# First-layer expert weights staged in three buffers, filled by DMAs from the scalar queue instead of vector-engine copies

A Trainium2 kernel in raw Bass, reviewed for correctness before it was run.

## The reference

~~~python
import numpy as np
import jax
import jax.numpy as jnp
def _softmax(x, axis=-1):
    return jax.nn.softmax(x, axis=axis)
def _gelu(x):
    return jax.nn.gelu(x, approximate=True)
def _silu(x):
    return jax.nn.silu(x)
def _sigmoid(x):
    return jax.nn.sigmoid(x)
def _layernorm(x, axis=-1, eps=1e-05):
    m = jnp.mean(x, axis=axis, keepdims=True)
    v = jnp.var(x, axis=axis, keepdims=True)
    return (x - m) / jnp.sqrt(v + eps)
def _scatter_add(tgt, idx, src, axis=0):
    return tgt.at[idx].add(src)
def _segment_sum(src, seg, n):
    return jax.ops.segment_sum(src, seg, n)
kernel_name = 'mk_adaln_ffn_d1_seqx_r4_291817'
def setup_inputs(seed: int=0):
    np.random.seed(seed)
    _w = jnp.asarray
    def _rec_inputs():
        import jax
        import jax.numpy as jnp
        _rk = jax.random.key(seed)
        x = 7.22e-05 + 1 * jax.random.normal(jax.random.fold_in(_rk, 1), (2, 1024, 256), jnp.float32)
        _lenS = 1024 - jax.random.randint(jax.random.fold_in(_rk, 7), (2,), 0, max(1, 1024 // 4) + 1, jnp.int32)
        _lenS2 = 1024 - jax.random.randint(jax.random.fold_in(_rk, 8), (2,), 0, max(1, 1024 // 4) + 1, jnp.int32)
        cond_8 = jax.random.uniform(jax.random.fold_in(_rk, 11), (2, 8), jnp.float32, 0.0, 0.999837)
        return (x, cond_8)
    x, cond_8 = _rec_inputs()
    def _L0_cond_setup():
        import jax, jax.numpy as jnp
        import numpy as np
        key = jax.random.key(seed)
        k1, k2, k3, k4, k5 = jax.random.split(key, 5)
        B, N, T, O, G = (32, 64, 256, 256, 8)
        x = jax.random.normal(k1, (B, N, T), dtype=jnp.float32)
        y = jax.random.uniform(k2, (B, G), dtype=jnp.float32)
        weight = jax.random.normal(k3, (G, O, T), dtype=jnp.float32) * (1.0 / np.sqrt(T))
        mask = jax.random.uniform(k4, (O, T), dtype=jnp.float32)
        bias = jax.random.normal(k5, (O,), dtype=jnp.float32)
        return {'x': x, 'y': y, 'weight': weight, 'mask': mask, 'bias': bias}
    _L0_cond_all = _L0_cond_setup()
    _L0_cond_in = {k: v for k, v in _L0_cond_all.items() if k in ('weight', 'mask', 'bias')}
    del _L0_cond_all
    def _L0_ffn_setup():
        import jax, jax.numpy as jnp
        import numpy as np
        B, S, D, H, E = (4, 512, 256, 1024, 8)
        key = jax.random.key(seed)
        ks = jax.random.split(key, 8)
        s_d = 1.0 / np.sqrt(D)
        s_h = 1.0 / np.sqrt(H)
        return {'x': jax.random.normal(ks[0], (B, S, D), dtype=jnp.float32), 'gate_w': jax.random.uniform(ks[1], (E, D), jnp.float32, -s_d, s_d), 'gate_b': jax.random.uniform(ks[2], (E,), jnp.float32, -s_d, s_d), 'w1': jax.random.uniform(ks[3], (E, H, D), jnp.float32, -s_d, s_d), 'b1': jax.random.uniform(ks[4], (E, H), jnp.float32, -s_d, s_d), 'w2': jax.random.uniform(ks[5], (E, D, H), jnp.float32, -s_h, s_h), 'b2': jax.random.uniform(ks[6], (E, D), jnp.float32, -s_h, s_h)}
    _L0_ffn_all = _L0_ffn_setup()
    _L0_ffn_in = {k: v for k, v in _L0_ffn_all.items() if k in ('gate_w', 'gate_b', 'w1', 'b1', 'w2', 'b2')}
    del _L0_ffn_all
    return {'x': x, 'cond_8': cond_8, 'L0_cond_weight': _L0_cond_in['weight'], 'L0_cond_mask': _L0_cond_in['mask'], 'L0_cond_bias': _L0_cond_in['bias'], 'L0_ffn_gate_w': _L0_ffn_in['gate_w'], 'L0_ffn_gate_b': _L0_ffn_in['gate_b'], 'L0_ffn_w1': _L0_ffn_in['w1'], 'L0_ffn_b1': _L0_ffn_in['b1'], 'L0_ffn_w2': _L0_ffn_in['w2'], 'L0_ffn_b2': _L0_ffn_in['b2']}
def reference(x, cond_8, L0_cond_weight, L0_cond_mask, L0_cond_bias, L0_ffn_gate_w, L0_ffn_gate_b, L0_ffn_w1, L0_ffn_b1, L0_ffn_w2, L0_ffn_b2):
    import jax
    import jax.numpy as jnp
    def _L0_cond_ref(x, y, weight, mask, bias):
        import jax, jax.numpy as jnp
        import numpy as np
        masked_w = weight * mask[None, :, :]
        w_bot = jnp.einsum('bg,got->bot', y, masked_w)
        return jnp.einsum('bnt,bot->bno', x, w_bot) + bias
    def _L0_ffn_ref(x, gate_w, gate_b, w1, b1, w2, b2):
        import jax, jax.numpy as jnp
        import numpy as np
        B, S, D, H, E = (4, 512, 256, 1024, 8)
        b, s, d = x.shape
        xf = x.reshape(-1, d)
        logits = xf @ gate_w.T + gate_b
        top1 = jnp.argmax(logits, axis=-1)
        out = jnp.zeros_like(xf)
        n_experts = w1.shape[0]
        for e in range(n_experts):
            h = jax.nn.relu(xf @ w1[e].T + b1[e])
            y = h @ w2[e].T + b2[e]
            out = out + jnp.where((top1 == e)[:, None], y, jnp.zeros((), y.dtype))
        return out.reshape(b, s, d)
    x = x + _L0_ffn_ref(_L0_cond_ref(x, cond_8, L0_cond_weight, L0_cond_mask, L0_cond_bias), L0_ffn_gate_w, L0_ffn_gate_b, L0_ffn_w1, L0_ffn_b1, L0_ffn_w2, L0_ffn_b2)
    return x
_drawn_inputs = setup_inputs
def setup_inputs(seed=0):
    import zlib
    import numpy as np
    out = dict(_drawn_inputs(seed))
    spreads = {}
    factors = {'L0_ffn_b1': 4.216, 'L0_ffn_b2': 3.278}
    for name, (base, spread) in spreads.items():
        noise = np.random.default_rng([zlib.crc32(name.encode()), seed]).standard_normal(out[name].shape)
        drawn = base * np.exp(spread * noise) if base else spread * noise
        out[name] = jnp.asarray(drawn.astype(out[name].dtype))
    for name, factor in factors.items():
        out[name] = (out[name] * factor).astype(out[name].dtype)
    return out
~~~

## The kernel before

This version passed the check below.

Parts that the change does not touch are left out, as marked.

~~~python
from contextlib import ExitStack
import concourse.bass as bass
from concourse import mybir
ALU = mybir.AluOpType
ACT = mybir.ActivationFunctionType
AX = mybir.AxisListType
F32 = mybir.dt.float32
F16 = mybir.dt.float16
BF16 = mybir.dt.bfloat16
I32 = mybir.dt.int32
P = 128
B, S, D = 2, 1024, 256
E, H, G = 8, 1024, 8
TOK = B * S
TT = TOK // P
TPB = S // P
KD = D // P
KH = H // P
SLOT_TILES = TOK // P + E - 1
ST = SLOT_TILES + 1
NT = SLOT_TILES + 3
CW = KD * D
CH = 1024
CPL = D * H // P // CH
CPE = 2 * CPL
CHUNKS = E * CPE
AHEAD = 4
POOL_SPLITS = 3
LOADED = 2 * CPE
EARLY = 7
PER_TILE = 2
WSCALE = 64.0
RING = 6
GATHERED = 4
HALF = KH * P // 2
SURE = TOK // P
LOOPS = (SURE - 2) // RING
AFTER = 2 + LOOPS * RING
STORES = ((0, 6), (6, 11), (11, 14), (14, 16))
assert POOL_SPLITS == EARLY - AHEAD
X16_PLACE = LOADED + AHEAD
EP = 32
CG = P // EP
FIRST_STORES = 2
XC = S // CG
def build(nc, x_t, x_rows, cond_y, cond_w, cond_mask, cond_bias, gate_t, gate_b, w_all, b1, b2, out):
    both_rows = nc.dram_tensor("both_rows", [TOK, 2 * D], F32, kind="Internal").ap()
    with ExitStack() as ctx:
        def sb(name, shape, dt=F32):
            return ctx.enter_context(nc.sbuf_tensor(name, shape, dt))
        def sem(name):
            return ctx.enter_context(nc.semaphore(name))
        wsp = sb("wsp", [P, (CHUNKS + AHEAD) * 2 * CH], F16)
        def place32(n):
            return wsp[:, bass.ds(n * 2 * CH, 2 * CH)].bitcast(F32)
        def hi_of(n):
            return wsp[:, bass.ds(n * 2 * CH, CH)]
        def lo_of(n):
            return wsp[:, bass.ds(n * 2 * CH + CH, CH)]
        at = (CHUNKS + AHEAD - 2 * CPE) * 2 * CH
        condw = wsp[:, at:at + CPE * 2 * CH].bitcast(F32).rearrange("p (g n) -> p g n", g=G)
        at += CPE * 2 * CH
        xT = wsp[:, at:at + CPE * 2 * CH].bitcast(F32).rearrange("p (k n) -> p k n", k=KD)
        x16 = wsp[:, X16_PLACE * 2 * CH:(X16_PLACE + 4) * 2 * CH].rearrange("p (a k n) -> p a k n", a=2, k=KD)
        stage = sb("stage", [P, TT * D + 5 * CW])
        xf = stage[:, 0:TT * D].rearrange("p (t n) -> p t n", n=D)
        at = TT * D
        wbot = stage[:, at:at + 2 * CW].rearrange("p (b k n) -> p b k n", b=B, k=KD)
        oh_slot = stage[:, at:at + TT * P // 2].bitcast(BF16).rearrange("p (t n) -> p t n", t=TT)
        at += 2 * CW
        w_t = stage[:, at:at + 2 * CW].bitcast(F16).rearrange("p (b a n) -> p b a n", b=B, a=2)
        at += 2 * CW
        mask = stage[:, at:at + CW]
        w1s = stage[:, 0:2 * CPL * CH].bitcast(F16).rearrange("p (b n) -> p b n", b=2)
        hT = sb("hT", [P, 2, 2, KH * P], F16)
        products = hT[:, :, :, :].rearrange("p b a n -> p (b a n)").bitcast(F32).rearrange("p (r n) -> p r n", n=CW)
        tables = hT[:, :, :, :].rearrange("p b a n -> p (b a n)").bitcast(F32)
        taken = [0]
        def table(words):
            taken[0] += words
            assert taken[0] <= 2 * KH * P
            return tables[:, taken[0] - words:taken[0]]
        logits_t = table(B * XC)
        pick = table(TT * E).rearrange("p (t e) -> p t e", e=E)
        per_tile = table(E * TT)
        upto = table(E * TT).rearrange("p (e t) -> p e t", e=E)
        place = table(E * TT).rearrange("p (e t) -> p e t", e=E)
        sel = table(TT * ST).rearrange("p (t n) -> p t n", n=ST)
        tok_rhs = table(TT * ST).bitcast(BF16).rearrange("p (t n) -> p t n", n=2 * ST)
        past = table(NT * E).rearrange("p (t e) -> p t e", e=E)
        b2_all = sb("b2_all", [P, E, D])
        y_all = sb("y_all", [P, B * G])
# ... lines 93 to 104 left out
        tile_no = sb("tile_no", [P, ST])
        tile_at = sb("tile_at", [P, NT])
        usual_goal = sb("usual_goal", [P, NT])
        tok_tile = sb("tok_tile", [P, TT])
        part_no = sb("part_no", [P, 1])
# ... lines 110 to 123 left out
        tok_of_slot = sb("tok_of_slot", [P, ST], I32)
        tile_e = sb("tile_e", [P, NT])
        goal_f = sb("goal_f", [P, 2, NT])
        same = sb("same", [P, NT])
        packed = sb("packed", [P, 4, ST])
        tile_expert = sb("tile_expert", [P, ST], I32)
        tile_plan = sb("tile_plan", [P, ST], I32)
        tiles_used = sb("tiles_used", [P, 2], I32)
        rows_in = sb("rows_in", [P, RING, 2 * D])
        xg, res = rows_in[:, :, 0:D], rows_in[:, :, D:2 * D]
        xs = sb("xs", [P, 2, 2, D], F16)
        psum = ctx.enter_context(nc.psum_tensor("psum", [P, 8, 512], F32))
        ps_prefix = psum[:, 0, 0:E * TT]
# ... lines 137 to 148 left out
        ld_x = [sem(f"ld_x{n}") for n in range(B)]
        ld_chunk = [sem(f"ld_chunk{n}") for n in range(CPE)]
        landed = sem("landed")
        consts = sem("consts")
# ... lines 153 to 175 left out
        rows_stored = [sem(f"rows_stored{n}") for n in range(len(STORES))]
        hi_ready = sem("hi_ready")
        lo_pool = sem("lo_pool")
        lo_late = sem("lo_late")
        oh_ready = sem("oh_ready")
        rank_ps = sem("rank_ps")
        dve_step = sem("dve_step")
        tok_rhs_ready = sem("tok_rhs_ready")
        tok_ps = sem("tok_ps")
        experts_known = sem("experts_known")
        routed = sem("routed")
        x_in = [sem(f"x_in{n}") for n in range(RING)]
        x_stored = sem("x_stored")
        stored = [sem(f"stored{n}") for n in range(RING)]
        xT_ps = sem("xT_ps")
        xhi_ready = sem("xhi_ready")
        xlo_ready = sem("xlo_ready")
        w1_ready = sem("w1_ready")
        h_ps = sem("h_ps")
        hhi_ready = sem("hhi_ready")
        hlo_ready = sem("hlo_ready")
        y_ps = sem("y_ps")
        y_ready = sem("y_ready")
        N_CONST = 11
        RANKS_AFTER = 3
        HIGH_AFTER = (7, 12)
        def quarter(q):
            return slice(q * TOK // 4, (q + 1) * TOK // 4)
        def late(i, n):
            return not isinstance(i, int) or i >= n
        class Plan:
            def __init__(self, eng, i):
                word = eng.value_load(tile_plan[0:1, bass.ds(i + 1, 1)], min_val=0, max_val=(1 << 18) - 1)
                self.expert, self.next_expert = word & 7, (word >> 3) & 7
                self.goal, self.next_goal = (word >> 6) & 31, (word >> 11) & 31
                self.same, self.next_same = (word >> 16) & 1, (word >> 17) & 1
        def following_plan(eng, i, plan):
            return None if isinstance(i, int) and i == SLOT_TILES - 1 else Plan(eng, i + 1)
        def split_chunks(eng, split, done, goal):
            more = goal - done
            with eng.If(more > 0):
                with eng.Fori(0, more) as m:
                    split(nc.s_assert_within(done + m, 0, CHUNKS - EARLY - 1, skip_runtime_bounds_check_because=
                                             "done + m < goal, which is at most CHUNKS - EARLY"))
            with eng.Else():
                eng.nop()
        def if_used(eng, used, i, work):
            if not isinstance(i, int) or i < SURE:
                work()
            elif i < SLOT_TILES:
                with eng.If(used > i):
                    work()
                with eng.Else():
                    eng.nop()
        def load_used(eng):
            return eng.value_load(tiles_used[0:1, 1:2], min_val=SURE, max_val=SLOT_TILES)
        def slot_tiles(eng, tile, plans=True):
            plan = tile(0, 0, 0, 1, plans and Plan(eng, 0))
            tile(1, 1, 1, 1, plan)
            with eng.Fori(0, LOOPS) as j:
                plan = plans and Plan(eng, RING * j + 2)
                for u in range(RING):
                    plan = tile(RING * j + 2 + u, u % 2, (2 + u) % RING, j + 1 + (2 + u) // RING, plan)
            plan = plans and Plan(eng, AFTER)
            for i in range(AFTER, SLOT_TILES):
                plan = tile(i, i % 2, i % RING, i // RING + 1, plan)
        block = ctx.enter_context(nc.Block())
        @block.sync
        def _(sp):
# ... lines 245 to 251 left out
            def load_chunk(e, q):
                src = w_all[bass.ds(e, 1), :, q * CH:(q + 1) * CH].rearrange("o p n -> (o p) n")
                sp.dma_start(place32(e * CPE + q + AHEAD), src).then_inc(ld_chunk[q], 16)
            def confirm(q, turn):
                sp.wait_ge(ld_chunk[q], 16 * turn)
                sp.sem_inc(landed, 1)
            def store_rows(n):
                t, end = STORES[n]
                sp.wait_ge(rows_ready, end)
                sp.dma_start(both_rows[t * P:end * P, 0:D].rearrange("(t p) d -> p t d", p=P),
                             xf[:, t:end, :]).then_inc(rows_stored[n], 16)
            for q in range(CPE):
                load_chunk(0, q)
            for e in range(1, LOADED // CPE):
                for q in range(CPE):
                    confirm(q, e)
                    load_chunk(e, q)
            for n in range(len(STORES)):
                store_rows(n)
            for q in range(CPE):
                confirm(q, LOADED // CPE)
            sp.wait_ge(x_in[1], 16)
            sp.wait_ge(wbot0_ready, 1)
            sp.wait_ge(wbot1_ready, 1)
            sp.wait_ge(rows_ps, TT)
            for n in range(len(STORES)):
                sp.wait_ge(rows_stored[n], 16)
            load_chunk(LOADED // CPE, 0)
            load_chunk(LOADED // CPE, 1)
            sp.dma_start(b2_all[:, :, :], b2.partition_broadcast(P)).then_inc(ld_b2, 16)
            with sp.Fori(LOADED // CPE, E - 1) as e:
                for q in range(CPE):
                    confirm(q, e + 1)
                    load_chunk(e + (q + 2) // CPE, (q + 2) % CPE)
            for q in range(CPE):
                confirm(q, E)
                if q + 2 < CPE:
                    load_chunk(E - 1, q + 2)
        @block.gpsimd
        def _(pool):
# ... lines 292 to 299 left out
            for n in range(1, 4):
                pool.wait_ge(product_ready, n + 1)
                g.tensor_tensor(acc, products[:, 0, :] if n == 1 else acc, products[:, n, :], ALU.add).then_inc(cond_sum, 1)
                pool.wait_ge(cond_sum, n)
            g.affine_select(out=before[:, :], in_=ones_h[:, :], compare_op=ALU.is_gt, fill=0.0, base=0,
# ... lines 305 to 310 left out
            iota(tile_no[:, :], [[1, ST]])
            iota(tile_at[:, :], [[P, NT]], base=-P)
            iota(tok_tile[:, :], [[1, TT]], base=-TT)
            iota(part_no[:, :], [[0, 1]], cm=1)
            iota(usual_goal[:, :], [[PER_TILE, NT]], base=-2 * PER_TILE)
            g.memset(same[:, :], 0.0).then_inc(consts, 1)
            g.memset(rows_in[:, :, :], 0.0).then_inc(pool_step, 1)
            for q in (0, 1, 3):
# ... lines 319 to 322 left out
            for n in range(POOL_SPLITS):
                pool.wait_ge(hi_ready, n + 1)
                raw = place32(n + AHEAD)
                g.tensor_scalar(raw, raw, WSCALE, 1.0, ALU.mult, ALU.mult).then_inc(raw_scaled, 1)
                pool.wait_ge(raw_scaled, n + 1)
                g.tensor_tensor(lo_of(n), raw, hi_of(n), ALU.subtract).then_inc(lo_pool, 1)
            def token(i):
                return bass.IndirectOffsetOnAxis(ap=tok_of_slot[:, i:i + 1], axis=0)
            def gather(i):
                if i >= RING:
                    pool.wait_ge(stored[i % RING], 16 * (i // RING))
                g.indirect_dma_start(rows_in[:, i % RING, :], None, both_rows, token(i),
                                     bounds_check=TOK - 1, oob_is_err=False).then_inc(x_in[i % RING], 16)
            def scatter(i):
                pool.wait_ge(y_ready, i + 1)
                g.indirect_dma_start(out, token(i), res[:, i % RING, :], None,
                                     bounds_check=TOK - 1, oob_is_err=False).then_inc(stored[i % RING], 16)
            pool.wait_ge(pool_step, 3)
            for n in range(len(STORES)):
# ... lines 342 to 346 left out
            pool.wait_ge(experts_known, 1)
            used = load_used(pool)
            for i in range(SLOT_TILES):
                if_used(pool, used, i + GATHERED, lambda: gather(i + GATHERED))
                if_used(pool, used, i, lambda: scatter(i))
            for i in range(SURE - RING, SLOT_TILES):
                if_used(pool, used, i, lambda: pool.wait_ge(stored[i % RING], 16 * (i // RING + 1)))
        @block.scalar
        def _(act):
# ... lines 356 to 373 left out
            def high(n):
                act.wait_ge(landed, n + 1)
                if n >= AHEAD:
                    act.wait_ge(lo_pool, n - AHEAD + 1)
                a.mul(hi_of(n), place32(n + AHEAD), WSCALE).then_inc(hi_ready, 1)
            act.wait_ge(gate_ps, 1)
            a.copy(gate_w[:, 0, :], ps_gate[0]).then_inc(gate_w_ready, 1)
# ... lines 381 to 398 left out
            def high_late(m):
                act.wait_ge(landed, m + EARLY + 1)
                act.wait_ge(lo_late, m + 1)
                a.mul(hi_of(m + EARLY), place32(m + EARLY + AHEAD), WSCALE).then_inc(hi_ready, 1)
            for n in range(B + len(HIGH_AFTER), EARLY):
                high(n)
            act.wait_ge(experts_known, 1)
            def x_hi(i, b):
                act.wait_ge(xT_ps, i + 1)
                if late(i, 2):
                    act.wait_ge(h_ps, 2 * i - 2)
                for k in range(KD):
                    last = a.activation(xs[:, b, 0, k * P:(k + 1) * P], ps_xT[b][:, k * P:(k + 1) * P], ACT.Identity,
                                        bias=bias_col[:, k:k + 1])
                last.then_inc(xhi_ready, 1)
            def seed_h(i, b, e):
                if late(i, 2):
                    act.wait_ge(hlo_ready, 2 * i - 2)
                a.mul(psum[:, 1 + 2 * b:3 + 2 * b, :].rearrange("p q (c n) -> p (q c) n", n=P),
                      b1_col[:, bass.ds(e * KH, KH)].unsqueeze(2).to_broadcast([P, KH, P]), WSCALE).then_inc(h_seeded, 1)
            def seed_y(i, b, e):
                if late(i, 2):
                    act.wait_ge(y_ready, i - 1)
                a.mul(ps_y[b], b2_all[:, bass.ds(e, 1), :].rearrange("p a n -> p (a n)"),
                      WSCALE * WSCALE).then_inc(y_seeded, 1)
            def h_hi(i, b):
                if late(i, 2):
                    act.wait_ge(y_ps, i - 1)
                for q in range(2):
                    act.wait_ge(h_ps, 2 * i + q + 1)
                    a.activation(hT[:, b, 0, q * HALF:(q + 1) * HALF], ps_h[b][q], ACT.Relu).then_inc(hhi_ready, 1)
            used = load_used(act)
            plan = Plan(act, -1)
            act.wait_ge(ld_b1, 16)
            act.wait_ge(primed, 1)
            seed_h(0, 0, plan.next_expert)
            x_hi(0, 0)
            split_chunks(act, high_late, 0, plan.goal)
            split_chunks(act, high_late, plan.goal, plan.next_goal)
            def tile(i, b, r, turn, plan):
                if_used(act, used, i + 1, lambda: x_hi(i + 1, 1 - b))
                if_used(act, used, i + 2, lambda: split_chunks(act, high_late, plan.goal, plan.next_goal))
                next_plan = following_plan(act, i, plan)
                if_used(act, used, i + 1, lambda: seed_h(i + 1, 1 - b, plan.next_expert))
                if_used(act, used, i, lambda: h_hi(i, b))
                if not late(i, 1):
                    act.wait_ge(ld_b2, 16)
                if_used(act, used, i, lambda: seed_y(i, b, plan.expert))
                return next_plan
            slot_tiles(act, tile)
        @block.vector
        def _(dve):
            v = nc.vector
            step = [0]
            def then(ins):
                ins.then_inc(dve_step, 1)
                step[0] += 1
                dve.wait_ge(dve_step, step[0])
            dve.wait_ge(ld_y, 16)
            acc = wbot[:, 0, :, :].rearrange("p k n -> p (k n)")
            for n in range(G):
                if n % 2 == 0:
                    dve.wait_ge(ld_cw[n // 2], 16)
                if n == 0:
                    then(v.tensor_scalar(acc, condw[:, 0, :], y_all[:, 0:1], None, ALU.mult))
                else:
                    then(v.scalar_tensor_tensor(acc, condw[:, n, :], y_all[:, n:n + 1], acc, ALU.mult, ALU.add))
            dve.wait_ge(ld_mask, 16)
# ... lines 467 to 493 left out
            def low(n):
                dve.wait_ge(hi_ready, n + 1)
                v.scalar_tensor_tensor(lo_of(n), place32(n + AHEAD), WSCALE, hi_of(n),
                                       ALU.mult, ALU.subtract).then_inc(lo_late, 1)
            def low_late(m):
                dve.wait_ge(hi_ready, m + EARLY + 1)
                v.scalar_tensor_tensor(lo_of(m + EARLY), place32(m + EARLY + AHEAD), WSCALE, hi_of(m + EARLY),
                                       ALU.mult, ALU.subtract).then_inc(lo_late, 1)
            def over_e(t):
                return t.unsqueeze(2).to_broadcast([P, TT, E])
# ... lines 504 to 507 left out
            then(v.tensor_reduce(best[:, :], logits, AX.X, ALU.max))
            then(v.tensor_tensor(pick[:, :, :], logits, over_e(best[:, :]), ALU.is_equal))
            then(v.tensor_tensor(pick[:, :, :], pick[:, :, :], e_bc, ALU.mult))
            then(v.tensor_reduce(first[:, :], pick[:, :, :], AX.X, ALU.min))
            v.tensor_tensor(oh[:, :, :].rearrange("p e t -> p t e"), e_bc, over_e(first[:, :]),
                            ALU.is_equal).then_inc(oh_ready, 1)
            dve.wait_ge(rank_ps, 1)
            then(v.tensor_copy(per_tile[:, :], ps_count))
# ... lines 516 to 536 left out
            then(v.tensor_tensor(sel[:, :, :], tile_no[:, :].unsqueeze(1).to_broadcast([P, TT, ST]),
                                 slot_hi[:, :].unsqueeze(2).to_broadcast([P, TT, ST]), ALU.is_equal))
            v.tensor_scalar(tok_rhs[:, :, 0:ST], sel[:, :, :], part_no[:, 0:1], None, ALU.mult)
            v.tensor_tensor(tok_rhs[:, :, ST:2 * ST], sel[:, :, :],
                            tok_tile[:, :].unsqueeze(2).to_broadcast([P, TT, ST]), ALU.mult).then_inc(tok_rhs_ready, 1)
            for t in range(TT):
                v.tensor_scalar(oh_slot[:, t, :], iota_r[:, :], slot_lo[:, t:t + 1], None, ALU.is_equal).then_inc(tok_rhs_ready, 1)
            dve.wait_ge(tok_ps, 1)
            then(v.tensor_copy(tok_f[:, :], ps_tok))
            then(v.scalar_tensor_tensor(tok_sum[:, :], tok_f[:, ST:2 * ST], float(P), tok_f[:, 0:ST], ALU.mult, ALU.add))
            v.tensor_scalar(tok_of_slot[:, :], tok_sum[:, :], float(TOK), None, ALU.add).then_inc(routed, 1)
            then(v.tensor_tensor(past[:, :, :], ends[:, :].unsqueeze(1).to_broadcast([P, NT, E]),
                                 tile_at[:, :].unsqueeze(2).to_broadcast([P, NT, E]), ALU.is_le))
            then(v.tensor_reduce(tile_e[:, :], past[:, :, :], AX.X, ALU.add))
            then(v.tensor_scalar(tile_e[:, :], tile_e[:, :], float(E - 1), None, ALU.min))
            v.tensor_copy(tile_expert[:, :], tile_e[:, 1:1 + ST])
            then(v.tensor_scalar(goal_f[:, 0, :], tile_e[:, :], float(CPE), float(CPE - EARLY), ALU.mult, ALU.add))
            then(v.tensor_tensor(goal_f[:, 0, :], goal_f[:, 0, :], usual_goal[:, :], ALU.max))
            then(v.tensor_scalar(goal_f[:, 1, :], goal_f[:, 0, :], float(CHUNKS - EARLY), 0.0, ALU.min, ALU.max))
            v.tensor_tensor(same[:, 2:NT], tile_e[:, 2:NT], tile_e[:, 0:NT - 2], ALU.is_equal)
            then(v.tensor_scalar(tiles_used[:, 0:1], ends[:, E - 1:E], 1.0, None, ALU.mult))
            v.tensor_scalar(tiles_used[:, 1:2], tiles_used[:, 0:1], 7, None, ALU.logical_shift_right)
            v.scalar_tensor_tensor(packed[:, 0, :], tile_e[:, 1:1 + ST], 8.0, tile_e[:, 0:ST], ALU.mult, ALU.add)
            then(v.scalar_tensor_tensor(packed[:, 1, :], goal_f[:, 1, 2:2 + ST], 32.0, goal_f[:, 1, 1:1 + ST], ALU.mult, ALU.add))
            v.scalar_tensor_tensor(packed[:, 2, :], packed[:, 1, :], 64.0, packed[:, 0, :], ALU.mult, ALU.add)
            then(v.scalar_tensor_tensor(packed[:, 3, :], same[:, 1:1 + ST], 2.0, same[:, 0:ST], ALU.mult, ALU.add))
            then(v.scalar_tensor_tensor(tile_plan[:, :], packed[:, 3, :], 65536.0, packed[:, 2, :], ALU.mult, ALU.add))
            v.nop().then_inc(experts_known, 1)
            dve.wait_ge(experts_known, 1)
            dve.wait_ge(lo_pool, POOL_SPLITS)
            dve.wait_ge(tok_ps, 1)
            def w1_into(b, expert):
                v.tensor_copy(w1s[:, b, :], wsp[:, bass.ds(expert * (CPE * 2 * CH), CPL * 2 * CH)]).then_inc(w1_ready, 1)
            def w1_copy(i, b, plan):
                dve.wait_ge(lo_late, plan.goal + AHEAD)
                if late(i, 2):
                    dve.wait_ge(h_ps, 2 * i - 2)
                    with dve.If(plan.next_same == 0):
                        w1_into(b, plan.next_expert)
                    with dve.Else():
                        dve.wait_ge(w1_ready, i)
                        dve.nop().then_inc(w1_ready, 1)
                else:
                    w1_into(b, plan.next_expert)
            def x_lo(i, b):
                dve.wait_ge(xhi_ready, i + 1)
                for k in range(KD):
                    last = v.scalar_tensor_tensor(xs[:, b, 1, k * P:(k + 1) * P], ps_xT[b][:, k * P:(k + 1) * P],
                                                  bias_col[:, k:k + 1], xs[:, b, 0, k * P:(k + 1) * P],
                                                  ALU.add, ALU.subtract)
                last.then_inc(xlo_ready, 1)
            def h_lo(i, b):
                for q in range(2):
                    dve.wait_ge(hhi_ready, 2 * i + q + 1)
                    v.scalar_tensor_tensor(hT[:, b, 1, q * HALF:(q + 1) * HALF], ps_h[b][q], 0.0,
                                           hT[:, b, 0, q * HALF:(q + 1) * HALF], ALU.max, ALU.subtract).then_inc(hlo_ready, 1)
            def y_out(i, b, r):
                dve.wait_ge(y_ps, i + 1)
                v.scalar_tensor_tensor(res[:, r, :], ps_y[b], 1.0 / (WSCALE * WSCALE), res[:, r, :],
                                       ALU.mult, ALU.add).then_inc(y_ready, 1)
            used = load_used(dve)
            plan = Plan(dve, -1)
            for n in range(FIRST_STORES):
                dve.wait_ge(rows_stored[n], 16)
            with dve.If(plan.next_expert == 0):
                w1_into(0, 0)
            with dve.Else():
                dve.nop()
            low(POOL_SPLITS)
            low(POOL_SPLITS + 1)
            x_lo(0, 0)
            for n in range(POOL_SPLITS + 2, EARLY):
                low(n)
            for n in range(FIRST_STORES, len(STORES)):
                dve.wait_ge(rows_stored[n], 16)
            split_chunks(dve, low_late, 0, plan.goal)
            with dve.If(plan.next_expert > 0):
                w1_copy(0, 0, plan)
            with dve.Else():
                dve.nop()
            split_chunks(dve, low_late, plan.goal, plan.next_goal)
            def tile(i, b, r, turn, plan):
                if_used(dve, used, i + 1, lambda: w1_copy(i + 1, 1 - b, plan))
                if_used(dve, used, i + 1, lambda: x_lo(i + 1, 1 - b))
                if late(i, 2):
                    if_used(dve, used, i - 2, lambda: y_out(i - 2, b, (r - 2) % RING))
                if_used(dve, used, i + 2, lambda: split_chunks(dve, low_late, plan.goal, plan.next_goal))
                next_plan = following_plan(dve, i, plan)
                if_used(dve, used, i, lambda: h_lo(i, b))
                return next_plan
            slot_tiles(dve, tile)
            for i in (SLOT_TILES - 2, SLOT_TILES - 1):
                if_used(dve, used, i, lambda: y_out(i, i % 2, i % RING))
        @block.tensor
        def _(pe):
            t_ = nc.tensor
            def turn_w(b):
                pe.wait_ge([wbot0_ready, wbot1_ready][b], 1)
                for kt in range(KD):
                    for ko in range(KD):
                        last = t_.transpose(ps_wT[b][:, kt * D + ko * P:kt * D + ko * P + P],
                                            wbot[:, b, ko, kt * P:kt * P + P], ident[:, :])
                last.then_inc(wT_ps, 1)
            def fold_gate(b):
                for kt in range(KD):
                    for ko in range(KD):
                        last = t_.matmul(ps_gate[b][:, kt * EP:(kt + 1) * EP], wbot[:, b, ko, kt * P:kt * P + P],
                                         gate[:, ko, 0:EP], start=(ko == 0), stop=(ko == KD - 1))
                last.then_inc(gate_ps, 1)
            def rows(t):
                b = t // TPB
# ... lines 648 to 654 left out
                for k in range(KD):
                    for xp, wp in ((0, 0), (0, 1), (1, 0)):
                        last = t_.matmul(ps_rows[t % 4], x16[:, xp, k, t * P:(t + 1) * P],
                                         w_t[:, b, wp, k * D:(k + 1) * D], start=(k + xp + wp == 0),
                                         stop=(k == KD - 1 and xp == 1))
                last.then_inc(rows_ps, 1)
            def gate_logits(b):
                pe.wait_ge(ld_x[b], 16)
                pe.wait_ge(gate_w_ready, b + 1)
                tokens = xT[:, :, b * S:(b + 1) * S].rearrange("p k (h j n) -> p k j h n", j=CG, n=P)
                for k in range(KD):
                    for j in range(CG):
                        last = t_.matmul(ps_logits_t[b][j * EP:(j + 1) * EP, :], gate_w[:, b, k * EP:(k + 1) * EP],
                                         tokens[:, k, j, :, :], start=(k == 0), stop=(k == KD - 1))
                last.then_inc(logits_t_ps, 1)
            def turn_logits(b):
                pe.wait_ge(logits_t_ready, b + 1)
                for h in range(XC // P):
                    n = b * XC + h * P
                    last = t_.transpose(ps_logits[:, n:n + P], logits_t[:, n:n + P], ident[:, :])
                return last
            def keep_clock_up(n):
                for _ in range(n):
                    t_.matmul(psum[:, 6, :], ones_h[:, :], ones_h[:, :].unsqueeze(1).to_broadcast([P, 4, P]),
                              start=True, stop=True)
            pe.wait_ge(consts, 2)
# ... lines 681 to 686 left out
            for ko in range(KD):
                last = t_.matmul(ps_gate_bias, gate[:, ko, :], bias_col[:, ko:ko + 1], start=(ko == 0), stop=(ko == KD - 1))
            last.then_inc(gate_bias_ps, 1)
            gate_logits(0)
            pe.wait_ge(wbot1_ready, 1)
# ... lines 692 to 701 left out
            oh_f = oh[:, :, :].rearrange("p e t -> p (e t)")
            t_.matmul(ps_prefix, before[:, :], oh_f, start=True, stop=True)
            t_.matmul(ps_count, ones_h[:, :], oh_f, start=True, stop=True).then_inc(rank_ps, 1)
            for t in range(RANKS_AFTER, TT):
                rows(t)
            for t in range(TT):
                pe.wait_ge(tok_rhs_ready, t + 2)
                last = t_.matmul(ps_tok, oh_slot[:, t, :], tok_rhs[:, t, :], start=(t == 0), stop=(t == TT - 1))
            last.then_inc(tok_ps, 1)
            pe.wait_ge(routed, 1)
            pe.wait_ge(rows_ready, TT)
            keep_clock_up(20)
            for bank in range(1, 7):
                last = t_.matmul(psum[:, bank, :], ones_h[:, :], ones_h[:, :].unsqueeze(1).to_broadcast([P, 4, P]),
                                 start=True, stop=True)
            last.then_inc(primed, 1)
            pe.wait_ge(experts_known, 1)
            def turn_x(i, b, r, turn):
                pe.wait_ge(x_in[r], 16 * turn)
                if late(i, 2):
                    pe.wait_ge(xlo_ready, i - 1)
                for k in range(KD):
                    last = t_.transpose(ps_xT[b][:, k * P:(k + 1) * P], xg[:, r, k * P:(k + 1) * P], ident[:, :])
                last.then_inc(xT_ps, 1)
            def layer1(i, b):
                pe.wait_ge(w1_ready, i + 1)
                pe.wait_ge(xlo_ready, i + 1)
                pe.wait_ge(h_seeded, i + 1)
                for c in range(KH):
                    o = ps_h[b][c // 4][:, (c % 4) * P:(c % 4 + 1) * P]
                    for k in range(KD):
                        for wp, xp in ((0, 0), (0, 1), (1, 0)):
                            w = k * 2 * CH + wp * CH + c * P
                            last = t_.matmul(o, w1s[:, b, w:w + P], xs[:, b, xp, k * P:(k + 1) * P],
                                             start=False, stop=(c % 4 == 3 and k == KD - 1 and wp == 1),
                                             skip_group_check=True)
                    if c % 4 == 3:
                        last.then_inc(h_ps, 1)
            def layer2(i, b):
                e = pe.value_load(tile_expert[0:1, bass.ds(i, 1)], min_val=0, max_val=E - 1)
                pe.wait_ge(y_seeded, i + 1)
                for c in range(KH):
                    if c % 4 == 0:
                        pe.wait_ge(hlo_ready, 2 * i + c // 4 + 1)
                    chunk = CPL + c * D // CH
                    high = wsp[:, bass.ds(e * (CPE * 2 * CH) + chunk * 2 * CH + c * D % CH, D)]
                    low = wsp[:, bass.ds(e * (CPE * 2 * CH) + chunk * 2 * CH + CH + c * D % CH, D)]
                    for hp, w in ((0, high), (1, high), (0, low)):
                        last = t_.matmul(ps_y[b], hT[:, b, hp, c * P:(c + 1) * P], w,
                                         start=False, stop=(c == KH - 1 and w is low), skip_group_check=True)
                last.then_inc(y_ps, 1)
            used = load_used(pe)
            turn_x(0, 0, 0, 1)
            def tile(i, b, r, turn, plan=None):
                if_used(pe, used, i + 1, lambda: turn_x(i + 1, 1 - b, (r + 1) % RING, turn + (1 if r == RING - 1 else 0)))
                if_used(pe, used, i, lambda: layer1(i, b))
                if late(i, 1):
                    if_used(pe, used, i - 1, lambda: layer2(i - 1, 1 - b))
            slot_tiles(pe, tile, plans=False)
            i = SLOT_TILES - 1
            if_used(pe, used, i, lambda: layer2(i, i % 2))
def kernel(x, cond_8, L0_cond_weight, L0_cond_mask, L0_cond_bias, L0_ffn_gate_w, L0_ffn_gate_b,
           L0_ffn_w1, L0_ffn_b1, L0_ffn_w2, L0_ffn_b2):
    import numpy as np
    import concourse.bacc as bacc
    from concourse.bass_utils import run_bass_kernel_spmd
    def c(a):
        return np.ascontiguousarray(a)
    def padded_gate(a):
        return np.tile(np.pad(a, ((0, 0), (0, EP - E))), (1, CG))
    x, y, cw, cm, cb, gw, gb, w1, b1, w2, b2 = map(np.asarray, (
        x, cond_8, L0_cond_weight, L0_cond_mask, L0_cond_bias, L0_ffn_gate_w, L0_ffn_gate_b,
        L0_ffn_w1, L0_ffn_b1, L0_ffn_w2, L0_ffn_b2))
    rows = x.reshape(TOK, D)
# ... lines 776 to 791 left out
    args = [nc.dram_tensor(n, a.shape, mybir.dt.from_np(a.dtype), kind="ExternalInput").ap() for n, a in arrays.items()]
    out = nc.dram_tensor("out", (TOK, D), F32, kind="ExternalOutput").ap()
# ... lines 794 to 797 left out
~~~

## The change

The change takes the per-tile copy of an expert's first-layer weights off the vector engine. From slot tile 2 on, the scalar queue issues an SBUF-to-SBUF DMA two tiles ahead into one of three `w1s` buffers. The third buffer reuses the part of `stage` that held `wbot`, `oh_slot` and `w_t`. A tile whose expert matches that of three tiles earlier skips the transfer and only advances the buffer's semaphore, and the tensor engine waits on one semaphore per buffer.

~~~diff
--- before.py
+++ after.py
@@ -30,8 +30,9 @@
 EARLY = 7
 PER_TILE = 2
 WSCALE = 64.0
 RING = 6
+W1_BUFS = 3
 GATHERED = 4
 HALF = KH * P // 2
 SURE = TOK // P
 LOOPS = (SURE - 2) // RING
@@ -70,9 +71,9 @@
         at += 2 * CW
         w_t = stage[:, at:at + 2 * CW].bitcast(F16).rearrange("p (b a n) -> p b a n", b=B, a=2)
         at += 2 * CW
         mask = stage[:, at:at + CW]
-        w1s = stage[:, 0:2 * CPL * CH].bitcast(F16).rearrange("p (b n) -> p b n", b=2)
+        w1s = stage[:, 0:W1_BUFS * CPL * CH].bitcast(F16).rearrange("p (b n) -> p b n", b=W1_BUFS)
         hT = sb("hT", [P, 2, 2, KH * P], F16)
         products = hT[:, :, :, :].rearrange("p b a n -> p (b a n)").bitcast(F32).rearrange("p (r n) -> p r n", n=CW)
         tables = hT[:, :, :, :].rearrange("p b a n -> p (b a n)").bitcast(F32)
         taken = [0]
@@ -190,8 +191,9 @@
         xT_ps = sem("xT_ps")
         xhi_ready = sem("xhi_ready")
         xlo_ready = sem("xlo_ready")
         w1_ready = sem("w1_ready")
+        w1_in = [sem(f"w1_in{n}") for n in range(W1_BUFS)]
         h_ps = sem("h_ps")
         hhi_ready = sem("hhi_ready")
         hlo_ready = sem("hlo_ready")
         y_ps = sem("y_ps")
@@ -426,8 +428,17 @@
                     act.wait_ge(y_ps, i - 1)
                 for q in range(2):
                     act.wait_ge(h_ps, 2 * i + q + 1)
                     a.activation(hT[:, b, 0, q * HALF:(q + 1) * HALF], ps_h[b][q], ACT.Relu).then_inc(hhi_ready, 1)
+            def w1_load(i, r, turn, plan):
+                act.wait_ge(lo_late, plan.goal + AHEAD)
+                if late(i, W1_BUFS):
+                    act.wait_ge(h_ps, 2 * i - 4)
+                with act.If(plan.next_same == 0):
+                    act.dma_start(w1s[:, r % W1_BUFS, :],
+                                  wsp[:, bass.ds(plan.next_expert * (CPE * 2 * CH), CPL * 2 * CH)]).then_inc(w1_in[r % W1_BUFS], 16)
+                with act.Else():
+                    act.sem_inc(w1_in[r % W1_BUFS], 16)
             used = load_used(act)
             plan = Plan(act, -1)
             act.wait_ge(ld_b1, 16)
             act.wait_ge(primed, 1)
@@ -440,8 +451,9 @@
                 if_used(act, used, i + 2, lambda: split_chunks(act, high_late, plan.goal, plan.next_goal))
                 next_plan = following_plan(act, i, plan)
                 if_used(act, used, i + 1, lambda: seed_h(i + 1, 1 - b, plan.next_expert))
                 if_used(act, used, i, lambda: h_hi(i, b))
+                if_used(act, used, i + 2, lambda: w1_load(i + 2, (r + 2) % RING, turn + (1 if r >= RING - 2 else 0), next_plan))
                 if not late(i, 1):
                     act.wait_ge(ld_b2, 16)
                 if_used(act, used, i, lambda: seed_y(i, b, plan.expert))
                 return next_plan
@@ -552,9 +564,9 @@
             v.tensor_copy(tile_expert[:, :], tile_e[:, 1:1 + ST])
             then(v.tensor_scalar(goal_f[:, 0, :], tile_e[:, :], float(CPE), float(CPE - EARLY), ALU.mult, ALU.add))
             then(v.tensor_tensor(goal_f[:, 0, :], goal_f[:, 0, :], usual_goal[:, :], ALU.max))
             then(v.tensor_scalar(goal_f[:, 1, :], goal_f[:, 0, :], float(CHUNKS - EARLY), 0.0, ALU.min, ALU.max))
-            v.tensor_tensor(same[:, 2:NT], tile_e[:, 2:NT], tile_e[:, 0:NT - 2], ALU.is_equal)
+            v.tensor_tensor(same[:, W1_BUFS + 1:NT], tile_e[:, W1_BUFS + 1:NT], tile_e[:, 1:NT - W1_BUFS], ALU.is_equal)
             then(v.tensor_scalar(tiles_used[:, 0:1], ends[:, E - 1:E], 1.0, None, ALU.mult))
             v.tensor_scalar(tiles_used[:, 1:2], tiles_used[:, 0:1], 7, None, ALU.logical_shift_right)
             v.scalar_tensor_tensor(packed[:, 0, :], tile_e[:, 1:1 + ST], 8.0, tile_e[:, 0:ST], ALU.mult, ALU.add)
             then(v.scalar_tensor_tensor(packed[:, 1, :], goal_f[:, 1, 2:2 + ST], 32.0, goal_f[:, 1, 1:1 + ST], ALU.mult, ALU.add))
@@ -566,19 +578,11 @@
             dve.wait_ge(lo_pool, POOL_SPLITS)
             dve.wait_ge(tok_ps, 1)
             def w1_into(b, expert):
                 v.tensor_copy(w1s[:, b, :], wsp[:, bass.ds(expert * (CPE * 2 * CH), CPL * 2 * CH)]).then_inc(w1_ready, 1)
-            def w1_copy(i, b, plan):
+            def w1_copy(b, plan):
                 dve.wait_ge(lo_late, plan.goal + AHEAD)
-                if late(i, 2):
-                    dve.wait_ge(h_ps, 2 * i - 2)
-                    with dve.If(plan.next_same == 0):
-                        w1_into(b, plan.next_expert)
-                    with dve.Else():
-                        dve.wait_ge(w1_ready, i)
-                        dve.nop().then_inc(w1_ready, 1)
-                else:
-                    w1_into(b, plan.next_expert)
+                w1_into(b, plan.next_expert)
             def x_lo(i, b):
                 dve.wait_ge(xhi_ready, i + 1)
                 for k in range(KD):
                     last = v.scalar_tensor_tensor(xs[:, b, 1, k * P:(k + 1) * P], ps_xT[b][:, k * P:(k + 1) * P],
@@ -610,14 +614,15 @@
             for n in range(FIRST_STORES, len(STORES)):
                 dve.wait_ge(rows_stored[n], 16)
             split_chunks(dve, low_late, 0, plan.goal)
             with dve.If(plan.next_expert > 0):
-                w1_copy(0, 0, plan)
+                w1_copy(0, plan)
             with dve.Else():
                 dve.nop()
             split_chunks(dve, low_late, plan.goal, plan.next_goal)
             def tile(i, b, r, turn, plan):
-                if_used(dve, used, i + 1, lambda: w1_copy(i + 1, 1 - b, plan))
+                if not late(i, 1):
+                    w1_copy(1, plan)
                 if_used(dve, used, i + 1, lambda: x_lo(i + 1, 1 - b))
                 if late(i, 2):
                     if_used(dve, used, i - 2, lambda: y_out(i - 2, b, (r - 2) % RING))
                 if_used(dve, used, i + 2, lambda: split_chunks(dve, low_late, plan.goal, plan.next_goal))
@@ -722,18 +727,21 @@
                     pe.wait_ge(xlo_ready, i - 1)
                 for k in range(KD):
                     last = t_.transpose(ps_xT[b][:, k * P:(k + 1) * P], xg[:, r, k * P:(k + 1) * P], ident[:, :])
                 last.then_inc(xT_ps, 1)
-            def layer1(i, b):
-                pe.wait_ge(w1_ready, i + 1)
+            def layer1(i, b, r, turn):
+                if late(i, 2):
+                    pe.wait_ge(w1_in[r % W1_BUFS], 32 * turn - (32 if r < 2 else 16 if r < 5 else 0))
+                else:
+                    pe.wait_ge(w1_ready, i + 1)
                 pe.wait_ge(xlo_ready, i + 1)
                 pe.wait_ge(h_seeded, i + 1)
                 for c in range(KH):
                     o = ps_h[b][c // 4][:, (c % 4) * P:(c % 4 + 1) * P]
                     for k in range(KD):
                         for wp, xp in ((0, 0), (0, 1), (1, 0)):
                             w = k * 2 * CH + wp * CH + c * P
-                            last = t_.matmul(o, w1s[:, b, w:w + P], xs[:, b, xp, k * P:(k + 1) * P],
+                            last = t_.matmul(o, w1s[:, r % W1_BUFS, w:w + P], xs[:, b, xp, k * P:(k + 1) * P],
                                              start=False, stop=(c % 4 == 3 and k == KD - 1 and wp == 1),
                                              skip_group_check=True)
                     if c % 4 == 3:
                         last.then_inc(h_ps, 1)
@@ -753,9 +761,9 @@
             used = load_used(pe)
             turn_x(0, 0, 0, 1)
             def tile(i, b, r, turn, plan=None):
                 if_used(pe, used, i + 1, lambda: turn_x(i + 1, 1 - b, (r + 1) % RING, turn + (1 if r == RING - 1 else 0)))
-                if_used(pe, used, i, lambda: layer1(i, b))
+                if_used(pe, used, i, lambda: layer1(i, b, r, turn))
                 if late(i, 1):
                     if_used(pe, used, i - 1, lambda: layer2(i - 1, 1 - b))
             slot_tiles(pe, tile, plans=False)
             i = SLOT_TILES - 1
~~~

## The check

The check is the build for the chip, then a run in the instruction-level simulator with its race detector on. The run must end, and the outputs must be finite and agree with the reference within bounds. The ways it can end:

A. it passes
B. a data race: two accesses to the same memory (SBUF, PSUM or DRAM) that nothing orders, a PSUM bank conflict among them
C. a semaphore race: a wait that different increments can meet, or an increment or clear that is not ordered with a wait and can change what the wait sees
D. deadlock or hang: instructions wait on each other for ever, whether the build finds the cycle, the simulator stops, or the run times out
E. NaN or inf turns up in an output or on the way
F. wrong values: finite, but they differ from the reference by more than the check allows
G. a read of memory that was never written or still holds another tile's data, or an access out of bounds
H. the build refuses the kernel: no space, an operand or instruction that the hardware rules do not allow, or a check of the builder such as low-precision accumulation
I. the chip stops the program with an error

## The review, before the run

**Third buffer.** `w1s` now spans `stage` columns 0 to 6144 of 6656. Buffers 0 and 1 cover `xf` (0:4096) as before. Buffer 2 covers `wbot`/`oh_slot` (4096:5120) and `w_t` (5120:6144), and `mask` starts at 6144.
- The first DMA into buffer 2 is `w1_load(2)`, issued after `h_hi(0)` has waited for `h_ps` of 2.
- That count comes from `layer1(0)`, which follows `turn_w`, `fold_gate`, `rows` and the `ps_tok` matmuls in PE program order.
- PE waited for the writers of those operands, so they are ordered too.

**Buffer reuse.** Tile i takes buffer i%3, last read by `layer1(i-3)`, which ends at `h_ps` = 2(i-3)+2 = 2i-4. That is the value in `act.wait_ge(h_ps, 2 * i - 4)`. Tile 3 overwrites the DVE copy of tile 0 only after `h_ps` 2. The `rows_stored` waits on DVE precede that copy, so the `xf` stores are ordered as well.

**`w1_in` counts.** Buffer 2 serves tiles 2, 5, 8; buffer 0 serves 3, 6, 9; buffer 1 serves 4, 7, 10.
- `32 * turn - (...)` gives 16, 16, 16, 32, 32, 32, 48, 48 for tiles 2 to 9, which are the right ordinals.
- Loads cover tile 2 (from tile 0), 3 (from tile 1), 4 to 15 (from the loop, i = 2..13) and 16 to 22 (conditional on `used`). PE waits only for used tiles.
- A semaphore mixes DMA increments with `act.sem_inc(..., 16)`. The increment for tile i+3 follows `h_ps` 2i+2, hence follows PE's wait for tile i. No wait can be met by the wrong increment.

**Plan indexing.** `next_plan` is `Plan(i + 1)`, so `next_expert`, `next_same` and `goal` describe tile i+2. `next_same` there is `same[i+3]`, which compares tile i+2 with tile i-1, the buffer's previous occupant. `same[0:4]` stays zero from the memset. Both slices have 22 elements.

**Weight data.**
- `act.wait_ge(lo_late, plan.goal + AHEAD)` covers all four chunks of the expert, because `low(3..6)` supplies the 4.
- Each DVE low part waited on `hi_ready`, so ACT's own high-part writes are complete before the DMA reads them.
- Chunks 0 to 2 are covered by ACT's `lo_pool` waits in `high(4..6)`.
- `layer2` also reads `wsp`. Both branches of `w1_load` signal after the `lo_late` wait, so PE inherits that order.

**Waits removed from DVE.** The old `w1_copy` waited on `h_ps`, which also guarded `x_lo` overwriting `xs`. `x_hi` still waits `act.wait_ge(h_ps, 2 * i - 2)` and `x_lo` waits on `xhi_ready`, so the order survives. PE still waits `xlo_ready`, which lies later in the DVE stream than the former `w1_ready` increment.

**Deadlock.** In tile i ACT waits for low parts that DVE makes in its tile i, before `h_lo(i)`. DVE needs `x_hi(i+1)` and the high parts, both issued earlier by ACT in that tile, and `y_ps` i-1. That count needs only older work, seeds and loads among it. No cycle appears.

**Build and shapes.** Source and destination are both [128, 4096] fp16. The largest source end is 7·8192+4096 = 61440 of 73728 columns. The file already uses register-addressed SBUF DMAs (`load_chunk`), nested `If` and `sem_inc`. There is no cast, so HWDGE suffices, in line with the Trainium skill's "DMA: Bandwidth & Descriptors". The copy is bit-exact, so numerics do not change.

**Least trust.** `w1_load` deserves the least: it mixes increment sources on `w1_in`, and it uses `plan.next_expert` inside a nested branch when `seed_h` uses it again in the next tile. The orderings above close the first point. The second rests on the builder evaluating such expressions correctly across branches.

Chances: A 0.81, B 0.04, C 0.05, D 0.02, E 0.01, F 0.03, G 0.01, H 0.03, I 0.00.

Forecast: A

## The result

The version passed the check. It also gave the right result on a Trainium2 chip.

## An earlier try

An earlier version of this change gave wrong values:

~~~text
output 0 (2, 1024, 256): relative error 1.473e-01 (under 2e-2 is asked for); farthest at (1, 228, 28): -2.327329158782959 for 0.15384608507156372
~~~

From that version to this one:

~~~diff
--- before.py
+++ after.py
@@ -559,19 +559,19 @@
             v.tensor_scalar(tok_of_slot[:, :], tok_sum[:, :], float(TOK), None, ALU.add).then_inc(routed, 1)
             then(v.tensor_tensor(past[:, :, :], ends[:, :].unsqueeze(1).to_broadcast([P, NT, E]),
                                  tile_at[:, :].unsqueeze(2).to_broadcast([P, NT, E]), ALU.is_le))
             then(v.tensor_reduce(tile_e[:, :], past[:, :, :], AX.X, ALU.add))
             then(v.tensor_scalar(tile_e[:, :], tile_e[:, :], float(E - 1), None, ALU.min))
             v.tensor_copy(tile_expert[:, :], tile_e[:, 1:1 + ST])
             then(v.tensor_scalar(goal_f[:, 0, :], tile_e[:, :], float(CPE), float(CPE - EARLY), ALU.mult, ALU.add))
             then(v.tensor_tensor(goal_f[:, 0, :], goal_f[:, 0, :], usual_goal[:, :], ALU.max))
             then(v.tensor_scalar(goal_f[:, 1, :], goal_f[:, 0, :], float(CHUNKS - EARLY), 0.0, ALU.min, ALU.max))
-            v.tensor_tensor(same[:, W1_BUFS:NT], tile_e[:, W1_BUFS:NT], tile_e[:, 0:NT - W1_BUFS], ALU.is_equal)
+            v.tensor_tensor(same[:, W1_BUFS + 1:NT], tile_e[:, W1_BUFS + 1:NT], tile_e[:, 1:NT - W1_BUFS], ALU.is_equal)
             then(v.tensor_scalar(tiles_used[:, 0:1], ends[:, E - 1:E], 1.0, None, ALU.mult))
             v.tensor_scalar(tiles_used[:, 1:2], tiles_used[:, 0:1], 7, None, ALU.logical_shift_right)
             v.scalar_tensor_tensor(packed[:, 0, :], tile_e[:, 1:1 + ST], 8.0, tile_e[:, 0:ST], ALU.mult, ALU.add)
             then(v.scalar_tensor_tensor(packed[:, 1, :], goal_f[:, 1, 2:2 + ST], 32.0, goal_f[:, 1, 1:1 + ST], ALU.mult, ALU.add))
             v.scalar_tensor_tensor(packed[:, 2, :], packed[:, 1, :], 64.0, packed[:, 0, :], ALU.mult, ALU.add)
             then(v.scalar_tensor_tensor(packed[:, 3, :], same[:, 1:1 + ST], 2.0, same[:, 0:ST], ALU.mult, ALU.add))
             then(v.scalar_tensor_tensor(tile_plan[:, :], packed[:, 3, :], 65536.0, packed[:, 2, :], ALU.mult, ALU.add))
             v.nop().then_inc(experts_known, 1)
             dve.wait_ge(experts_known, 1)
~~~

## Why

The version holds. The earlier try decides the riskiest place, which is the skip flag for the first tile in each buffer.

**The skip flag.** `iota(tile_at[:, :], [[P, NT]], base=-P)` makes entry n stand for slot tile n-1, so `tile_e[0]` is a placeholder before the first tile. No end offset should lie at or below -128, so its count is 0, which looks like expert 0.
- `w1_load(i + 2, ...)` takes `next_plan`, which is `Plan(i + 1)`. Its `next_same` is `same[i + 3]`. The first load, tile 2 in tile call 0, therefore reads `same[3]`.
- Buffer 2 has no earlier occupant then. Tiles 0 and 1 are copied by DVE into buffers 0 and 1.
- The printed version compares from index 4 (`W1_BUFS + 1`) and leaves `same[3]` at the zero of `g.memset(same[:, :], 0.0)`. Tile 2 always loads.
- `same[4]` compares tile 3 with tile 0, which really filled buffer 0. From there each skip rests on the previous occupant of the same buffer.

**The earlier slip.** `same[:, W1_BUFS:NT]` against `tile_e[:, 0:NT - W1_BUFS]` differs in one element only: `same[3]` became tile 2 against the placeholder. When tile 2 belongs to expert 0, the flag is 1, the DMA is skipped, and `act.sem_inc(w1_in[r % W1_BUFS], 16)` still releases PE.
- `layer1(2)` then multiplied by what `oh_slot` and `w_t` had left in `stage`. Those bytes had been written and, read as fp16, were finite. PE's read was properly ordered. That fits wrong values, not NaN or a race: relative error 1.473e-01.
- In the old code the same off-by-one comparison, `tile_e[:, 2:NT]` against `tile_e[:, 0:NT - 2]`, was harmless. It touched tile 1, which `w1_copy` loaded without looking at the flag.

**Reuse of a buffer.** Tile i overwrites what `layer1(i-3)` read, and that ends at `h_ps` 2(i-3)+2 = 2i-4, the value in `act.wait_ge(h_ps, 2 * i - 4)`. In the present order `h_hi(i-2)` on the same queue has already waited for `h_ps` 2i-2, so this line is a second guard: lowering it alone would not let the DMA overwrite weights still being read (not run).

**Buffer counts.** For r = 2 on turn 1, PE waits for 32 - 16 = 16. For r = 5 on turn 1 it waits for 32, and for r = 0 on turn 2 for 64 - 32 = 32. These are the first and second increments of 16 on the buffer's `w1_in`; DVE's copies of tiles 0 and 1 do not count there. Sixteen too few would let PE start before its DMA had landed (not run).

**One DMA in flight per semaphore.** The next increment on `w1_in[n]`, by DMA or by `sem_inc`, follows the `h_ps` of the tile that consumed the previous one. The two sources cannot fill in for each other.

**Source data.** `act.wait_ge(lo_late, plan.goal + AHEAD)` covers the low parts of the expert. Pool made those of chunks 0 to 2, for which DVE waited on `lo_pool`, and DVE has made the rest by the same tile call, before `h_lo(i)`, so ACT does not wait on anything behind its own later work.

**Not settled.** No run removes a wait. Which tiles took the skip branch in the final run, and how many of tiles 16 to 22 were used, is not shown. That tile 2 belonged to expert 0 is inferred from the failure and the one-line diff. No timing is shown.

## On a chip

A chip's DMA engines finish independently. The code waits for a full 16 per fill with one transfer in flight per semaphore, which is what the Trainium skill's "DMA: Bandwidth & Descriptors" asks for. The same page also asks for a dedicated DMA semaphore that is 0 at its first DMA use; `act.sem_inc` on `w1_in` departs from the first and, where tile 3 or 4 is skipped, from the second. The result states that this version was also right on a Trainium2 chip; other inputs and routings on a chip are not shown.

## The review in hindsight

The forecast was right. The step that decided it is in "Plan indexing": `next_same` is `same[i+3]`, it compares tile i+2 with tile i-1, and "`same[0:4]` stays zero from the memset". That range holds `same[3]`, the one element in which the earlier failing try differed.

The review was thin there. It did not say why `same[3]` has to be zero: buffer 2 is empty before tile 2, and `tile_e[0]` is a placeholder that equals expert 0. Its size check, "Both slices have 22 elements", cannot catch the slip, because the earlier slices also matched each other with 23 elements each.

It placed the least trust in the mixed increments on `w1_in` and in expressions evaluated inside a branch. It closed the first by ordering. It left the second to the builder, and the run raised no objection.

## What to carry to other kernels

When a change adds buffers to a scheme that skips reloading, check the first use of every buffer: the skip flag must be false until something has really been loaded there. Look for placeholder entries before the first element, because one that equals a real id can turn on a skip that older code never consulted. Matching slice lengths do not show that a shifted comparison starts at the right index. A skip path that still signals its semaphore can, when the skip is wrong, give finite wrong values over old data, which neither ordering nor written-memory checks need report.
